# A change to a kernel

A Trainium2 kernel in raw Bass. Each change is traced through the code before it is run; then its result is given, and at the end why.

## The inputs

The reference program's inputs, by name, type and shape:

~~~text
x: float32 [8, 128, 512]
ctx_4096: float32 [8, 128, 512]
mask_BxSxS2_bk0: bool [8, 128, 128]
mask_BxSxS2_ff0: float32 [8, 128, 128]
L0_xattn_position_bias: float32 [32, 128, 128]
L0_xattn_ln_weight: float32 [512]
L0_xattn_w_q: float32 [4096, 512]
L0_xattn_w_k: float32 [4096, 512]
L0_xattn_w_v: float32 [4096, 512]
L0_xattn_w_out: float32 [512, 4096]
L0_ffn_W_org: float32 [512, 512]
L0_ffn_lora_down: float32 [8, 512, 64]
L0_ffn_lora_up: float32 [8, 64, 512]
L0_ffn_lora_keys: float32 [8, 128]
L0_ffn_Wq: float32 [128, 512]
L1_xattn_Wq: float32 [512, 512]
L1_xattn_Wk: float32 [512, 128]
L1_xattn_Wv: float32 [512, 128]
L1_xattn_Wo: float32 [512, 512]
L1_ffn_Wq: float32 [64, 512]
L1_ffn_Wr: float32 [48, 64]
L1_ffn_aux_keys: float32 [128, 64]
L1_ffn_aux_values: float32 [128, 512]
L1_ffn_Wvd: float32 [32, 512]
L1_ffn_Wvu: float32 [512, 32]
L1_ffn_Wu1: float32 [128, 512]
L1_ffn_bu1: float32 [128]
L1_ffn_Wu2: float32 [1, 128]
L1_ffn_bu2: float32 [1]
L1_ffn_gate_w1: float32 []
L1_ffn_gate_bias: float32 []
L1_ffn_log_rel: float32 [128]
L2_xattn_conv_w: float32 [1, 2, 7]
L2_xattn_bn_gamma: float32 [1]
L2_xattn_bn_beta: float32 [1]
L2_ffn_W_base: float32 [512, 512]
L2_ffn_b_base: float32 [512]
L2_ffn_W_router: float32 [8, 512]
L2_ffn_lora_A: float32 [8, 16, 512]
L2_ffn_lora_B: float32 [8, 512, 16]
L3_xattn_wq: float32 [512, 4096]
L3_xattn_wk: float32 [512, 1024]
L3_xattn_wv: float32 [512, 1024]
L3_xattn_wo: float32 [4096, 512]
L3_ffn_route_w: float32 [8, 512]
L3_ffn_A: float32 [8, 16, 512]
L3_ffn_Bw: float32 [8, 512, 16]
~~~

## The kernel

This version passes the check below. Parts that the changes do not touch are left out, as marked.

~~~python
import numpy as np
import concourse.bass as bass
from concourse import mybir
from contextlib import ExitStack
F32 = mybir.dt.float32
F32R = mybir.dt.float32r
U8 = mybir.dt.uint8
ALU = mybir.AluOpType
ACT = mybir.ActivationFunctionType
AX = mybir.AxisListType
P = 128
B = 8
D = 512
# ... lines 14 to 43 left out
        self.bank = [ctx.enter_context(nc.psum_tensor(f"bank{n}", [P, 512], F32)) for n in range(8)]
# ... lines 45 to 78 left out
def norm_stage(core, xn, xt, loads, act_first=None, pool_then=None, act_then=None, dve_then=None):
# ... lines 80 to 151 left out
def l0_attention(core, dram):
    nc, x, bank = core.nc, core.x, core.bank
    with ExitStack() as ctx:
# ... lines 155 to 207 left out
        def ring_at(t, what):
            first = isinstance(t, int) and t == 0
            return PER * t + OFFSET[what] + (8 if first and what == "qk1" else 0)
# ... lines 211 to 220 left out
        with nc.Block() as block:
# ... lines 222 to 344 left out
            def _(pe):
                def project(at, bk, w, n_w, src, n):
                    wait(pe, ring_drained, at - 3)
                    part = slice(n * HALF, (n + 1) * HALF)
                    for c in range(DC):
                        mm = product(pe, bank[bk][:, :], [w[s][:, n_w, c, :] for s in range(2)],
                                     [src[s][:, c, part] for s in range(2)], c == 0, c == DC - 1)
                    mm.then_inc(ring_full, 1)
                def value_bank(at, bk, m):
                    wait(pe, ring_drained, at - 3)
                    for b in (2 * m, 2 * m + 1):
                        for c in range(DC):
                            mm = product(pe, bank[bk][:, (b % 2) * 2 * P:(b % 2 + 1) * 2 * P],
# ... lines 358 to 371 left out
                def scores(h, needed):
                    pe.wait_ge(ring_drained, needed)
# ... lines 374 to 404 left out
                def step(t, j, at, project_next, weigh_last):
                    h = 4 * t + j
                    v = v_a if j in (1, 2) else v_b
                    w = w_qk[(j + 1) % 2]
                    scores(h, own_qk(t, j) + 4)
                    if weigh_last:
                        transpose_probs(h - 1, (j + 1) % 2)
                    if project_next:
                        project(at, 0, w, 0, qin, 0)
                    if weigh_last:
                        weigh_values(h - 1, v, (j + 1) % 2)
                    if project_next:
                        project(at + 1, 1, w, 0, qin, 1)
                        project(at + 2, 2, w, 1, cin, 0)
                        project(at + 3, 3, w, 1, cin, 1)
# ... lines 420 to 444 left out
                def turn(t, first, last):
                    pe.wait_ge(qk_ready[1], 2 * t + 1)
                    step(t, 0, ring_at(t, "qk1"), True, not first)
# ... lines 448 to 450 left out
                    step(t, 1, ring_at(t, "qk2"), True, True)
                    project_v(2 * t + 1, ring_at(t, "v_b"))
                    pe.wait_ge(qk_ready[1], 2 * t + 2)
                    step(t, 2, ring_at(t, "qk3"), True, True)
# ... lines 455 to 457 left out
                    step(t, 3, ring_at(t, "qk0"), not last, True)
# ... lines 459 to 543 left out
            def _(dve):
# ... lines 545 to 566 left out
                def drain(at, bk, dst):
                    dve.wait_ge(ring_full, at + 1)
                    dve.tensor_copy(dst, bank[bk][:, :].rearrange("p (b n) -> p b n", b=dst.shape[1])
                                    if len(dst.shape) == 3 else bank[bk][:, :]).then_inc(ring_drained, 1)
                def drain_half(at, bk, dst, n):
                    drain(at, bk, dst[:, n * HALF:(n + 1) * HALF])
# ... lines 573 to 610 left out
                def step(t, j, at, drain_next, weigh_last):
                    h = 4 * t + j
                    add_bias(h, j % 2)
                    if weigh_last:
                        copy_probs(h - 1)
                    if drain_next:
                        drain_half(at, 0, q, 0)
                    if weigh_last:
                        heads_low(h - 1, (j + 1) % 2)
                    if drain_next:
                        drain_half(at + 1, 1, q, 1)
                    normalise(h, j % 2)
                    if drain_next:
                        drain_half(at + 2, 2, k, 0)
                        drain_half(at + 3, 3, k, 1)
# ... lines 626 to 684 left out
                def turn(t, first, last):
                    step(t, 0, ring_at(t, "qk1"), True, not first)
                    add_and_rank(ring_at(t, "out_b"), 2 * t, not first)
                    step(t, 1, ring_at(t, "qk2"), True, True)
                    values_and_rank(ring_at(t, "v_b"), v_b, 2 * t, True)
                    step(t, 2, ring_at(t, "qk3"), True, True)
# ... lines 691 to 693 left out
                    step(t, 3, ring_at(t, "qk0"), not last, True)
# ... lines 695 to 703 left out
def l0_ffn(core, dram):
    nc, x, bank = core.nc, core.x, core.bank
    E, R, EC = 8, 64, 4
    with ExitStack() as ctx:
# ... lines 708 to 711 left out
        w_q, keys = pair("w_q", [P, DC, P]), sb("keys", [P, E])
# ... lines 713 to 724 left out
        pieces = [("L0f_wq", w_q, 0, DC, P)]
# ... lines 726 to 757 left out
        with nc.Block() as block:
# ... lines 759 to 771 left out
            def _(pe):
# ... lines 773 to 780 left out
                for half in range(2):
                    for c in range(DC):
                        mm = product(pe, bank[half][:, :], [w_q[s][:, c, :] for s in range(2)],
# ... lines 784 to 869 left out
def l1_attention(core, dram):
    nc, x, bank = core.nc, core.x, core.bank
    KV, G, HD = L1_GROUPS, L1_QUERIES, L1_DIM
# ... lines 873 to 876 left out
    with ExitStack() as ctx:
# ... lines 878 to 881 left out
        w_q, w_o = pair("w_q", [P, DC, D]), pair("w_o", [P, G, D])
# ... lines 883 to 894 left out
        a, at = sb("a", [P, G, KV, HD]), pair("at", [P, G, P])
# ... lines 896 to 912 left out
        with nc.Block() as block:
# ... lines 914 to 920 left out
            def _(pool):
# ... lines 922 to 932 left out
                for n, w in enumerate((w_q, w_o)):
# ... lines 934 to 957 left out
            def _(pe):
# ... lines 959 to 983 left out
                for half in range(2):
                    pe.wait_ge(core.xt_copied, B * n_norm + (half + 1) * BH)
                    for g in range(G):
                        for c in range(DC):
                            mm = product(pe, q_bank(half, g)[:, :], [w_q[s][:, c, g * P:(g + 1) * P] for s in range(2)],
# ... lines 989 to 1059 left out
            def _(act):
                act.wait_ge(raw_loaded, 16)
                act.activation(w_q[0][:, :, :], raw[:, :, :], ACT.Copy).then_inc(w_hi, 1)
# ... lines 1063 to 1097 left out
            def _(dve):
# ... lines 1099 to 1141 left out
                def divide(b, g):
                    bk = bank[6][:, 0:KV * (HD + 1)].rearrange("p (n d) -> p n d", d=HD + 1)
                    dve.wait_ge(a_full, G * b + g + 1)
                    dve.reciprocal(inv[:, :], bk[:, :, HD]).then_inc(inv_done, 1)
                    dve.wait_ge(inv_done, G * b + g + 1)
                    dve.tensor_tensor(a[:, g, :, :], bk[:, :, 0:HD], wide(inv).to_broadcast([P, KV, HD]), ALU.mult
# ... lines 1148 to 1184 left out
def l1_ffn(core, dram):
    nc, x, bank = core.nc, core.x, core.bank
    BOT, RD, SLOTS, TOPK, VB = 64, 48, P, 8, 32
# ... lines 1188 to 1190 left out
    with ExitStack() as ctx:
# ... lines 1192 to 1194 left out
        w_q, w_r, keys = sb("w_q", [P, DC, BOT]), sb("w_r", [BOT, RD]), sb("keys", [BOT, SLOTS])
# ... lines 1196 to 1208 left out
        names = (("L1f_wq", w_q), ("L1f_wr", w_r), ("L1f_keys", keys), ("L1f_values", values), ("L1f_wvd", w_vd),
# ... lines 1210 to 1227 left out
        with nc.Block() as block:
# ... lines 1229 to 1234 left out
            def _(pe):
                pe.wait_ge(loaded, 16 * len(names))
                for half in range(2):
                    part = slice(half * HALF, (half + 1) * HALF)
                    for c in range(DC):
                        mm = product(pe, bank[half][0:BOT, :], [w_q[:, c, :]], [xt[:, c, part]], c == 0, c == DC - 1)
# ... lines 1241 to 1398 left out
def l2_attention(core, dram):
    nc, x, bank = core.nc, core.x, core.bank
# ... lines 1401 to 1404 left out
    with ExitStack() as ctx:
# ... lines 1406 to 1421 left out
        step = sem("step")
# ... lines 1423 to 1431 left out
        with nc.Block() as block:
# ... lines 1433 to 1498 left out
            def _(dve):
                steps = [0]
                def mark(instruction):
                    steps[0] += 1
                    instruction.then_inc(step, 1)
                def settle():
                    dve.wait_ge(step, steps[0])
# ... lines 1506 to 1574 left out
def routed_ffn(core, dram, name, top_k, softmax, base, scaling, out=None):
    nc, x, bank = core.nc, core.x, core.bank
    E, R = 8, 16
    with ExitStack() as ctx:
# ... lines 1579 to 1583 left out
        before = sb("before", [P, 1, E, E])
# ... lines 1585 to 1587 left out
        if out is None:
# ... lines 1589 to 1591 left out
        def loads(sp):
# ... lines 1593 to 1597 left out
            if out is None:
                sp.dma_start(ctx_raw[:, :, :], dram["ctx_t"]).then_inc(ctx_loaded, 16)
        norm_stage(core, xn, xt, loads)
        a_full, a_read, step, exp_in, exp_out = sem("a_full"), sem("a_read"), sem("step"), sem("exp_in"), sem("exp_out")
# ... lines 1602 to 1605 left out
        with nc.Block() as block:
            if out is not None:
# ... lines 1608 to 1615 left out
            def _(pool):
# ... lines 1617 to 1624 left out
                if out is None:
# ... lines 1626 to 1663 left out
            def _(act):
                if out is None:
# ... lines 1666 to 1675 left out
            def _(dve):
                steps = [0]
                def then(instruction):
                    steps[0] += 1
                    instruction.then_inc(step, 1)
                    dve.wait_ge(step, steps[0])
# ... lines 1682 to 1695 left out
                dve.tensor_tensor(wide[:, :, :, :], other, own, ALU.is_gt).then_inc(step, 1)
                dve.tensor_tensor(wide2[:, :, :, :], other, own, ALU.is_equal).then_inc(step, 1)
                steps[0] += 2
                dve.wait_ge(step, steps[0])
# ... lines 1700 to 1719 left out
                for b in range(B):
                    dve.wait_ge(o_full, b + 1)
                    dve.tensor_tensor(x[:, b, :], x[:, b, :], bank[4 + b % 4][:, :], ALU.add).then_inc(o_read, 1)
                    if out is None:
# ... lines 1724 to 1729 left out
def l3_attention(core, dram):
    nc, x, bank = core.nc, core.x, core.bank
    GROUPS, G = 8, 4
    HP = P // 2
    SCALE = 1.0 / float(np.sqrt(P))
    with ExitStack() as ctx:
# ... lines 1736 to 1741 left out
        w_q = [pair("w_q0", [P, 2, DC, P]), pair("w_q1", [P, 2, DC, P])]
# ... lines 1743 to 1749 left out
        def first_high(act):
            act.wait_ge(q_loaded, 32)
            act.activation(w_q[0][0][:, :, :, :], raw_q[:, :, :, :], ACT.Copy).then_inc(q_hi, 1)
            act.wait_ge(kv_loaded, 16)
            act.activation(w_kv[0][:, :, :, :], raw_kv[:, :, :, :], ACT.Copy).then_inc(kv_hi, 1)
        def first_low(pool):
            pool.wait_ge(q_hi, 1)
            pool.tensor_tensor(w_q[0][1][:, :, :, :], raw_q[:, :, :, :], as_f32(w_q[0][0][:, :, :, :]), ALU.subtract
# ... lines 1758 to 1764 left out
        q = [sb("q0", [P, T]), sb("q1", [P, T])]
# ... lines 1766 to 1782 left out
        v_full, v_act, v_dve = sem("v_full"), sem("v_act"), sem("v_dve")
# ... lines 1784 to 1786 left out
        OFFSET = {"q1": 0, "v": 2, "out23a": 4, "q2": 8, "out23b": 10, "q3": 14, "out01a": 16, "q0": 20, "k": 22,
                  "out01b": 24}
        MISSING = {"q1": 8, "v": 8, "q2": 4}
        def ring_at(g, what):
            first = isinstance(g, int) and g == 0
            return 4 + PER * g - 8 + OFFSET[what] + (MISSING.get(what, 0) if first else 0)
        OUT_LAST = ring_at(N - 1, "q0")
        def rope_at(g, what):
            return 4 + 10 * g + {"q1": 0, "q2": 2, "q3": 4, "q0": 6, "k": 8}[what]
# ... lines 1796 to 1800 left out
        with nc.Block() as block:
# ... lines 1802 to 1824 left out
            def _(pool):
# ... lines 1826 to 1837 left out
                    rotate(0, ring, dst, free)
                    rotate(1, ring, dst, free)
                rotate_both(0, q[0], 0)
                rotate_both(2, k, 0)
                split_low(1, raw_q, w_q[1], q_hi, q_ready)
                def turn(g, first, last):
                    h = G * g
                    rotate_both(ring_at(g, "q1"), q[1], 2 * h)
                    if not last:
                        split_low(g + 1, raw_kv, w_kv, kv_hi, kv_ready)
                    rotate_both(ring_at(g, "q2"), q[0], 2 * h + 2)
                    split_low(2 * g, raw_o, w_o, o_hi, o_ready)
                    if not last:
                        split_low(2 * g + 2, raw_q, w_q[0], q_hi, q_ready)
                    rotate_both(ring_at(g, "q3"), q[1], 2 * h + 4)
                    if not last:
                        rotate_both(ring_at(g, "q0"), q[0], 2 * h + 6)
                        rotate_both(ring_at(g, "k"), k, 2 * h + 8)
                    split_low(2 * g + 1, raw_o, w_o, o_hi, o_ready)
                    if not last:
                        split_low(2 * g + 3, raw_q, w_q[1], q_hi, q_ready)
                turns(turn, pool)
            @block.tensor
            def _(pe):
                def project(n, at, bk, w, n_w, src):
                    wait(pe, ring_drained, at + n - 3)
                    part = slice(n * HALF, (n + 1) * HALF)
                    for c in range(DC):
                        mm = product(pe, bank[bk + n][:, :], [w[s][:, n_w, c, :] for s in range(2)],
                                     [src[s][:, c, part] for s in range(2)], c == 0, c == DC - 1)
                    mm.then_inc(ring_full, 1)
                def project_both(at, bk, w, n_w, src):
                    project(0, at, bk, w, n_w, src)
                    project(1, at, bk, w, n_w, src)
                def transpose_values(g):
                    pe.wait_ge(ring_drained, ring_at(g, "v") + 2)
                    wait(pe, h_drained, 2 * G * g)
                    for half in range(2):
                        for y in range(BH):
                            b = half * BH + y
                            mm = pe.transpose(bank[6 + half][:, y * P:(y + 1) * P], vt[:, b * P:(b + 1) * P],
                                              core.ident[:, :])
                        mm.then_inc(v_full, 1)
                def scores(h, j, needed):
                    pe.wait_ge(rotated, needed)
                    wait(pe, scores_read, 2 * h)
                    for half in range(2):
                        for y in range(BH):
                            t = slice((half * BH + y) * P, (half * BH + y + 1) * P)
                            mm = product(pe, bank[4 + half][:, y * P:(y + 1) * P], [q[j % 2][:, t]], [k[:, t]], True,
                                         True)
                        mm.then_inc(scores_full, 1)
                def transpose_probs(h, j):
                    pe.wait_ge(probs_ready, h + 1)
                    wait(pe, h_drained, 2 * h)
                    for half in range(2):
                        for y in range(BH):
                            mm = pe.transpose(bank[6 + half][:, y * P:(y + 1) * P], probs[j % 2][:, half * BH + y, :],
                                              core.ident[:, :])
                        mm.then_inc(t_full, 1)
                def weigh_values(h):
                    for half in range(2):
                        pe.wait_ge((t_act, t_dve)[half], h + 1)
                        for y in range(BH):
                            b = half * BH + y
                            mm = product(pe, bank[6 + half][:, y * P:(y + 1) * P], [v[:, b, :]], [probs_t[:, b, :]],
                                         True, True)
                        mm.then_inc(h_full, 1)
                def project_out(u, s, at, batches, first_bank):
                    pe.wait_ge(o_ready, u + 1)
                    pe.wait_ge(h_drained, 4 * u + 4)
                    for n, b in enumerate(batches):
                        wait(pe, ring_drained, at + n - 3)
                        for j in range(2):
                            mm = product(pe, bank[(first_bank + n) % 4][:, :],
                                         [heads[s][t][:, j, b * P:(b + 1) * P] for t in range(2)],
                                         [w_o[t][:, j, :] for t in range(2)], j == 0, j == 1)
                        mm.then_inc(ring_full, 1)
                pe.wait_ge(q_ready, 1)
                project_both(0, 0, w_q[0], 0, qin)
# ... lines 1918 to 1925 stand in the diff
                        project(0, at, bk, w, n_w, qin)
                    if weigh_last:
                        weigh_values(h - 1)
                    if project_next:
                        project(1, at, bk, w, n_w, qin)
                def turn(g, first, last):
                    step(G * g, 0, rope_at(g, "q1"), ring_at(g, "q1"), 0, w_q[0], 1, True, not first)
                    for n in range(2):
                        project(n, ring_at(g, "v"), 2, w_kv, 1, cin)
                    if not first:
# ... lines 1936 to 1944 stand in the diff
                    project_out(2 * g, 0, ring_at(g, "out01a"), range(BH), 0)
                    if not last:
                        pe.wait_ge(q_ready, 2 * g + 3)
                    step(G * g + 3, 3, rope_at(g, "q3") + 2, ring_at(g, "q0"), 0, w_q[0], 0, not last, True)
                    if not last:
                        pe.wait_ge(kv_ready, g + 2)
                        project_both(ring_at(g, "k"), 2, w_kv, 0, cin)
                    project_out(2 * g, 0, ring_at(g, "out01b") - (4 if last else 0), range(BH, B), 0)
                turns(turn, pe)
                transpose_probs(G * N - 1, 3)
                weigh_values(G * N - 1)
                project_out(2 * N - 1, 1, OUT_LAST + 4, range(B), 0)
            @block.scalar
            def _(act):
                def exps(h, j):
                    act.wait_ge(top_ready, h + 1)
                    wait(act, inv_done, h)
                    for b in range(B):
                        act.activation(probs[j % 2][:, b, :], probs[j % 2][:, b, :], ACT.Exp, bias=top[:, b:b + 1],
                                       accum_out=row_sum[:, b:b + 1]).then_inc(exp_done, 1)
                def split_high(n, raw, w, loaded, per, hi, free):
                    act.wait_ge(loaded, per * (n + 1))
                    wait(act, ring_full, free)
                    sl = tuple(slice(None) for _ in raw.shape)
                    act.activation(w[0][sl], raw[sl], ACT.Copy).then_inc(hi, 1)
                def copy_probs(h):
                    act.wait_ge(t_full, 2 * h + 1)
                    act.activation(probs_t[:, 0:BH, :], bank[6][:, :].rearrange("p (b n) -> p b n", b=BH), ACT.Copy
                                   ).then_inc(t_act, 1)
                def heads_high(h, j):
                    for half in range(2):
                        act.wait_ge(h_full, 2 * h + half + 1)
                        act.activation(heads[j // 2][0][:, j % 2, half * HALF:(half + 1) * HALF], bank[6 + half][:, :],
                                       ACT.Copy).then_inc(h_hi, 1)
                split_high(1, raw_q, w_q[1], q_loaded, 32, q_hi, 0)
                def turn(g, first, last):
                    h = G * g
                    if not first:
                        copy_probs(h - 1)
                    exps(h, 0)
                    if not first:
                        wait(act, ring_full, ring_at(g - 1, "out01b") + 4)
                        heads_high(h - 1, 3)
                    if not last:
                        split_high(g + 1, raw_kv, w_kv, kv_loaded, 16, kv_hi, ring_at(g, "v") + 2)
                        split_high(2 * g + 2, raw_q, w_q[0], q_loaded, 32, q_hi, ring_at(g, "q1") + 2)
                    act.wait_ge(v_full, 2 * g + 1)
                    act.activation(v[:, 0:BH, :], bank[6][:, :].rearrange("p (b n) -> p b n", b=BH), ACT.Copy
                                   ).then_inc(v_act, 1)
                    copy_probs(h)
                    exps(h + 1, 1)
                    heads_high(h, 0)
                    split_high(2 * g, raw_o, w_o, o_loaded, 16, o_hi, 0 if first else ring_at(g, "out23b") + 4)
                    copy_probs(h + 1)
                    exps(h + 2, 2)
                    heads_high(h + 1, 1)
                    copy_probs(h + 2)
                    exps(h + 3, 3)
                    heads_high(h + 2, 2)
                    if not last:
                        split_high(2 * g + 3, raw_q, w_q[1], q_loaded, 32, q_hi, ring_at(g, "q3") + 2)
                    split_high(2 * g + 1, raw_o, w_o, o_loaded, 16, o_hi,
                               ring_at(g, "out01b") + 4 - (4 if last else 0))
                turns(turn, act)
                copy_probs(G * N - 1)
                heads_high(G * N - 1, 3)
            @block.vector
            def _(dve):
                def mask_scores(h, j):
                    wait(dve, t_full, 2 * (h - 1))
                    for half in range(2):
                        part = slice(half * BH, (half + 1) * BH)
                        dve.wait_ge(scores_full, 2 * h + half + 1)
                        dve.scalar_tensor_tensor(probs[j % 2][:, part, :],
                                                 bank[4 + half][:, :].rearrange("p (b n) -> p b n", b=BH), SCALE,
                                                 mask[:, part, :], ALU.mult, ALU.add).then_inc(scores_read, 1)
                    dve.wait_ge(scores_read, 2 * h + 2)
                    wait(dve, exp_done, B * h)
                    dve.tensor_reduce(top[:, :], probs[j % 2][:, :, :], AX.X, ALU.max).then_inc(top_raw, 1)
                    dve.wait_ge(top_raw, h + 1)
# ... lines 2025 to 2032 left out
                def rotate(n, ring, at, bk):
                    table = lambda part, n: rope[part, n:n + 1, :].to_broadcast([part.stop - part.start, BH, P])
                    low, high, whole = slice(0, HP), slice(HP, P), slice(0, P)
                    src = bank[bk + n][:, :].rearrange("p (b t) -> p b t", b=BH)
# ... lines 2037 to 2068 left out
                def step(h, j, ring, at, bk, rotate_next, weigh_last):
                    mask_scores(h, j)
                    if weigh_last:
                        copy_probs(h - 1)
                    if rotate_next:
                        rotate(0, ring, at, bk)
                    if weigh_last:
                        heads_low(h - 1, (j + 3) % 4)
                    if rotate_next:
                        rotate(1, ring, at, bk)
                    normalise(h, j)
                def turn(g, first, last):
                    step(G * g, 0, ring_at(g, "q1"), rope_at(g, "q1"), 0, True, not first)
# ... lines 2082 to 2087 left out
                    dve.tensor_copy(v[:, BH:B, :], bank[7][:, :].rearrange("p (b n) -> p b n", b=BH)
                                    ).then_inc(v_dve, 1)
                    step(G * g + 1, 1, ring_at(g, "q2"), rope_at(g, "q2"), 0, True, True)
                    if not first:
                        add_out(ring_at(g, "out23b"), range(BH, B), 2)
                    step(G * g + 2, 2, ring_at(g, "q3"), rope_at(g, "q3"), 2, True, True)
                    add_out(ring_at(g, "out01a"), range(BH), 0)
                    step(G * g + 3, 3, ring_at(g, "q0"), rope_at(g, "q0"), 0, not last, True)
                    if not last:
                        for n in range(2):
                            rotate(n, ring_at(g, "k"), rope_at(g, "k"), 2)
# ... lines 2099 to 2106 left out
        core = Core(nc, ctx)
# ... lines 2108 to 2181 left out
~~~

## The check

Each version is built for the chip and then run in the instruction-level simulator with its race detector on. The run must end, and the outputs must be finite and agree with the reference within bounds. A version can fail by a data race, a semaphore race, a deadlock, NaN or inf, wrong values, a read of memory that it has not written, or a refusal by the build. The simulator fills memory that was never written with NaN and refuses most reads of bytes that still belong to an earlier tile. The race detector takes semaphore waits and drains, with what follows from them, as order. Queue order serves between TensorE's matmuls and transposes, except in the row-tile case below; on another engine it does not order a compute instruction's write after an earlier compute instruction's read, whatever the distance. It also counts as data races, when nothing orders them, two engines on one PSUM bank and 32-partition quadrant, reads included; two matmuls from different row tiles of one tiling mode into one bank and quadrant; and two Pool instructions in which different Q7 cores both read or both write the same 16 partitions, the cores being counted from each operand's start partition. A wait on an engine's compute instruction covers its earlier compute instructions. Most reads of SBUF or PSUM bytes last written under another tensor's name are refused, padding included.

## Change 1, to the kernel above

~~~diff
--- before.py
+++ after.py
@@ -1918,8 +1918,11 @@
                 pe.wait_ge(kv_ready, 1)
                 pe.wait_ge(core.ctx2_split, DC)
                 project_both(2, 2, w_kv, 0, cin)
-                def step(h, j, needed, at, bk, w, n_w, project_next, weigh_last):
+                def step(h, j, needed, at, bk, w, n_w, project_next, weigh_last, new_values=None):
                     scores(h, j, needed)
+                    if new_values is not None:
+                        pe.wait_ge(v_act, new_values + 1)
+                        pe.wait_ge(v_dve, new_values + 1)
                     if weigh_last:
                         transpose_probs(h - 1, j + 3)
                     if project_next:
@@ -1936,9 +1939,7 @@
                         project_out(2 * g - 1, 1, ring_at(g, "out23a"), range(BH), 0)
                     transpose_values(g)
                     pe.wait_ge(q_ready, 2 * g + 2)
-                    pe.wait_ge(v_act, g + 1)
-                    pe.wait_ge(v_dve, g + 1)
-                    step(G * g + 1, 1, rope_at(g, "q1") + 2, ring_at(g, "q2"), 0, w_q[1], 0, True, True)
+                    step(G * g + 1, 1, rope_at(g, "q1") + 2, ring_at(g, "q2"), 0, w_q[1], 0, True, True, g)
                     if not first:
                         project_out(2 * g - 1, 1, ring_at(g, "out23b"), range(BH, B), 2)
                     step(G * g + 2, 2, rope_at(g, "q2") + 2, ring_at(g, "q3"), 2, w_q[1], 1, True, True)
~~~

### Trace

1. Hunks, in order.
   - Hunk 1: PE's `step` in `l3_attention` gains `new_values=None`. When it is set, waits on `v_act` and `v_dve` at `new_values + 1` run between `scores` and `transpose_probs`.
   - Hunk 2: the same two waits leave `turn`, where they stood after `pe.wait_ge(q_ready, 2 * g + 2)`. The call for j = 1 gains the trailing argument `g`. The net effect is that `scores(4g+1, ...)` (banks 4 and 5, `q[1]`, `k`, `scores_full`) runs ahead of the waits.

2. Argument binding. The call passes h = 4g+1, j = 1, needed, at, bk = 0, w = `w_q[1]`, n_w = 0, True, True, `g`, so `new_values` takes `g`. At g = 0 the test `is not None` still holds, so the wait value is 1, not a skipped wait. If g is a runtime value in a middle trip, the `None` test still works and `new_values + 1` is the former `g + 1`. The other three printed or partly printed calls in `turn` leave the default, and they had no v waits directly ahead of them. Binding is right.

3. Does `scores(4g+1)` overwrite anything that the v copies still read? `transpose_values(g)` writes banks 6 and 7. ACT copies `bank[6]` to `v[:, 0:BH, :]` and DVE copies `bank[7]` to `v[:, BH:B, :]`. `scores` writes `bank[4 + half]`, so banks 4 and 5, and reads `q[1]` and `k`. A PSUM collision needs the same bank and quadrant, as the Trainium skill states under PSUM. Banks 4/5 against 6/7 are different banks, and `v` is not touched by `scores`.

4. Did `scores` lean on the removed order for banks 4 and 5? The v_dve wait used to cover all earlier DVE work, `mask_scores(4g)` included. That reader increments `scores_read` itself, two per head. `wait(pe, scores_read, 2 * h)` asks 2 at g = 0 (h = 1), 10 at g = 1 (h = 5), and 8N-6 in the last turn. Each value is exactly both reads of head 4g. Closed by that wait.

5. Did it lean on the order for `q[1]` or `k`? `pe.wait_ge(rotated, needed)` has needed = `rope_at(g, "q1") + 2`: 6 at g = 0, 16 at g = 1. The count starts with q0 and k at 4 and adds 2 per rotation, so it includes both halves of q1 and everything earlier. The `rotated` increments themselves are left out, but step j = 2 uses the same form, `rope_at(g, "q2") + 2`, with no v wait between. The threshold is unchanged here, and it names the q1 rotation by itself rather than by way of the v copies.

6. Are banks 6 and 7 still protected before `transpose_probs(4g)`? In the new `step`, both v waits come before `if weigh_last: transpose_probs(h - 1, j + 3)`. The index `(j + 3) % 2` is 0, head 4g's buffer. At g = 0, v_act ≥ 1 and v_dve ≥ 1 mean that both bank reads have finished. `transpose_probs` then adds `probs_ready` ≥ 4g+1 and `h_drained` ≥ 8g. `weigh_values(4g)` reads `v` later still, so the new values have landed. The WAR and RAW edges survive.

7. Did a consumer use `scores_full` as a proxy for the v copies? DVE's `mask_scores(4g+1)` is issued after its own v copy and writes `probs[1]`. The previous readers there are the transposes of head 4g-1, covered by `wait(dve, t_full, 2 * (h - 1))` = 8g, and those transposes waited for that head's `probs_ready`. The reduction into `top` waits `exp_done` ≥ 8(4g+1), so ACT's reads of `top` for head 4g are covered directly. Pool's rotation into `q[1]` for q3 passes 2h+4 = 8g+4 as its free count, which is the end of `scores(4g+1)`, and needs nothing of `v`. ACT's `exps(4g+1)` follows its v copy in program order and waits `top_ready`. The reordering exposes none of these.

8. Can PE now block in a cycle? `scores(4g+1)` waits for q1's rotation and for `mask_scores(4g)`. DVE performs its share of both inside `step(4g)`, ahead of its v copy. Pool's q1 rotation is the first item in its turn. PE has issued the q1 projection and `transpose_values(g)` before either wait. The v copies need only `v_full` and the earlier work of their engines, none of which needs the scores of 4g+1. DVE lines 2082 to 2087 are left out, but they precede the v copy, and PE reaching `scores` sooner delays no increment they could need. No new cycle.

9. Projection side. `q_ready` ≥ 2g+2 stays ahead of `step`. `project(0, ...)` still follows the v waits and `transpose_probs`, and its wait `at + n - 3` is unchanged. At g = 0, at = 8 needs 5 drains, which covers ring item 4 in bank 0. Nothing moves there.

10. Weighing. The riskiest new access is PE writing banks 4 and 5 while ACT and DVE may still be copying from banks 6 and 7 into `v`. It is closed by `wait(pe, scores_read, 2 * h)` together with the disjoint banks, and the v waits still precede the first write to banks 6 and 7. No fault was found, so the forecast is that the version runs to the end with the same values.

Verdict before the run: it passes the check (chance of passing: 96 in 100).

### Result

The version passed the check. It also gave the right result on a Trainium2 chip.

## Why change 1 passed

A near version failed with a data race:

~~~text
PsumBankConflict: PSUM bank conflict (core 0): PE WRITE(bank6) and the earlier Activation READ(bank6) both use PSUM bank 6, partitions 0-31, and nothing orders them: the earlier instruction is Activation instruction #724 and engine PE is only synchronized with Activation instructions through #721.
Prior Instruction I-9496 : ACT Activation wait:S[l3x_v_full]>=1 out=[dt.float32@l3x_v_set:[[1024, 128], [1, 512]]] in=[dt.float32@bank6_set:[[512, 128], [1, 512]], 0, 1, 0] func=ActivationFunctionType.Copy  update:S[l3x_v_act]++1
[cut]
~~~

From that version to this one:

~~~diff
--- before.py
+++ after.py
@@ -1921,11 +1921,11 @@
                 def step(h, j, needed, at, bk, w, n_w, project_next, weigh_last, new_values=None):
                     scores(h, j, needed)
+                    if new_values is not None:
+                        pe.wait_ge(v_act, new_values + 1)
+                        pe.wait_ge(v_dve, new_values + 1)
                     if weigh_last:
                         transpose_probs(h - 1, j + 3)
                     if project_next:
                         project(0, at, bk, w, n_w, qin)
-                    if new_values is not None:
-                        pe.wait_ge(v_act, new_values + 1)
-                        pe.wait_ge(v_dve, new_values + 1)
                     if weigh_last:
                         weigh_values(h - 1)
~~~

The version holds because the two waits moved only past `scores`. `scores(4g+1, ...)` writes `bank[4 + half]`, so banks 4 and 5. `wait(pe, scores_read, 2 * h)` puts it after the reads of head 4g there. The v copies read banks 6 and 7, which it leaves alone.

The easy place to break is the next call, `transpose_probs(h - 1, j + 3)`, which writes banks 6 and 7. Its own waits do not cover the copies. `h_drained` counts head drains: at g = 0 the value asked is 0. `probs_ready` stands for the softmax of head 4g, and ACT runs `exps(h, 0)` ahead of its v copy. Only `pe.wait_ge(v_act, new_values + 1)` and the `v_dve` wait do, and here they stand before that call.

The near version put them after `transpose_probs` and `project(0, ...)`. Its message shows a PE write to bank 6 against ACT instruction #724, which waits `l3x_v_full` >= 1 and writes `l3x_v_set`: the v copy at g = 0. PE was ordered only through #721. The PE writer is likely the first `transpose_probs`, as the message does not name it.

The rule is the PSUM page's: two engines may not touch one bank and quadrant unordered. Bank 7 against DVE's copy is likely exposed in the same way there; not run.

The trace in hindsight. The forecast was right. Step 6 decided it: the v waits still precede the first write to banks 6 and 7. The near version's race on bank 6 shows that `probs_ready` and `h_drained`, which step 6 lists as added waits, do not replace them. 

Several steps leaned on lines left out, among them step 5 on the `rotated` increments, step 7 on how Pool uses its free count, step 8 on DVE's lines before its v copy. The simulator pass shows no race or deadlock from these in that run. The right result on the chip is a separate observation.

Step 10 calls the scores write the riskiest access. The near version shows that the transpose after it is the closer edge, which that step also names.

To carry over. When waits for a PSUM reader are moved later on TensorE, list the banks of each write they are moved past, and check that the waits still precede the first write to the reader's bank. Check too whether that write's remaining waits really cover that reader.
